# Patch embedding, rotary self-attention and a soft mixture of experts

A Trainium2 kernel in raw Bass, and a series of changes to it. Each change is traced through the code, then its result is given.

The kernel embeds image patches in nine 128-row tiles, joins them with text rows, runs attention over 32 batches of 113 tokens, and then routes all tokens through 64 experts with 32 slots each. Every engine has its own instruction stream. In attention, each step `b` works on up to six batches at once: it normalises batch `b + 3`, projects `b + 2`, turns `b + 1`, scores `b`, finishes `b - 1` and adds the residual of `b - 2`. The embedding is woven into steps -4 to 0, with its sums in four PSUM tensors `acc` and its results in `emb_sb` and the DRAM tensor `emb`. Buffers held in pairs alternate by the parity of the batch, and counting semaphores such as `xn_ok`, `q_ok`, `qmax_ok` and `h2_ok` order each write against the reads before and after it.

## The inputs

The reference program's inputs, by name, type and shape:

~~~text
x: float32 [32, 96, 96, 3]
txt: float32 [32, 77, 256]
L0_tok_W: float32 [256, 768]
L0_tok_b: float32 [256]
L0_attn_Wq: float32 [256, 256]
L0_attn_Wk: float32 [256, 256]
L0_attn_Wv: float32 [256, 256]
L0_attn_Wo: float32 [256, 256]
L0_ffn_phi_w: float32 [2048, 256]
L0_ffn_phi_b: float32 [2048]
L0_ffn_expert_w: float32 [64, 256, 256]
L0_ffn_expert_b: float32 [64, 256]
~~~

## The kernel

This version passes the check below. Parts that the changes do not touch are left out, as marked.

~~~python
import numpy as np
import concourse.bass as bass
from concourse import mybir
from contextlib import ExitStack
F32 = mybir.dt.float32
F32R = mybir.dt.float32r
ALU = mybir.AluOpType
ACT = mybir.ActivationFunctionType
AX_X = mybir.AxisListType.X
BATCH, PATCHES, WORDS, C = 32, 36, 77, 256
T = PATCHES + WORDS
TOKENS = BATCH * T
PDIM = 16 * 16 * 3
KP = PDIM // 128
KC = C // 128
HEADS, DH = 16, 16
EXPERTS, SLOTS = 64, 32
E = EXPERTS * SLOTS
EB = E // 128
EPB = 128 // SLOTS
EPS = 1e-5
CLIP_LO, CLIP_HI = -33000.0, 65000.0
GH = 4
GROUPS = HEADS // GH
FULL_TILES = TOKENS // 128
SHORT = TOKENS - FULL_TILES * 128
TILES = FULL_TILES + 1
COMBINE_RING = 4
TG = 4
# ... lines 30 to 35 left out
    def __sub__(self, n):
        return self + -n
# ... lines 38 to 40 left out
def val(n):
    return n if isinstance(n, int) else n.k * n.per + n.rest
def head_of(g, j):
    return 8 * (g // 2) + 2 * j + g % 2
def embed(nc, ctx, lasting, patches, wt, bias_row, emb, loads, identity, ident):
    tiles = BATCH * PATCHES // 128
    BANKS = 4
    turn = {-4: range(0, 1), -3: range(1, 3), -2: range(3, 6), -1: range(6, 8), 0: range(8, tiles)}
    sb = lambda name, shape, dt=F32: ctx.enter_context(nc.sbuf_tensor(f"embed_{name}", shape, dt, side="right"))
    sem = lambda name: lasting.enter_context(nc.semaphore(f"embed_{name}"))
    px = sb("px", [128, tiles, KP, 128])
    wt_sb = sb("wt_sb", [128, KP, C])
    bias = sb("tok_bias", [128, C])
    emb_sb = sb("emb_sb", [128, tiles, C])
    raw = [sb(f"raw{n}", list(hi.shape)) for n, (_, hi, _) in enumerate(loads)]
    with ExitStack() as banks:
        acc = [banks.enter_context(nc.psum_tensor(f"embed_acc{i}", [128, 512], F32)) for i in range(BANKS)]
# ... lines 58 to 65 left out
    emb_out = [sem("emb_out0"), sem("emb_out1"), sem("emb_out2")]
    def sync(sp, b):
        if b == -4:
            for i in range(2):
                part = slice(i * KP // 2, (i + 1) * KP // 2)
                sp.dma_start(wt_sb[:, part], wt[:, part]).then_inc(w_in[i], 16)
                if i == 0:
                    sp.dma_start(px[:, 0], patches[0]).then_inc(px_in[0], 16)
            sp.dma_start(bias[:], bias_row.broadcast_to([128, C])).then_inc(b_in, 16)
            for t in range(1, tiles):
                if t > 2:
                    sp.wait_ge(px_in[t - 2], 16)
                sp.dma_start(px[:, t], patches[t]).then_inc(px_in[t], 16)
                if t >= tiles // 2 and t - tiles // 2 < len(loads):
                    n = t - tiles // 2
                    sp.dma_start(raw[n][:], loads[n][0]).then_inc(raw_in[n], 16)
            return
        for t in turn[b]:
            sp.wait_ge(emb_ready, t + 1)
            sp.dma_start(emb[t * 128:(t + 1) * 128, :], emb_sb[:, t]).then_inc(emb_out[min(t, 2)], 16)
    def scalar(act, b):
        if b == -4:
            act.wait_ge(emb_ready, 1)
            act.dma_start(emb[0:128, :], emb_sb[:, 0]).then_inc(emb_out[0], 16)
        if b == -3:
            for n, (_, hi, _) in enumerate(loads):
                act.wait_ge(raw_in[n], 16)
                nc.scalar.activation(hi[:], raw[n][:], ACT.Copy).then_inc(hi_done, 1)
    def gpsimd(pool, b):
        pass
    def tensor(pe, b):
        if b == -4:
            pe.wait_ge(warm_ok, 1)
            for _ in range(5):
                nc.tensor.matmul(acc[BANKS - 1][:, 0:C], warm[:, 0:128], warm[:], start=True, stop=True)
        for t in turn[b]:
            pe.wait_ge(px_in[t], 16)
            if t >= BANKS:
                pe.wait_ge(emb_ready, t - BANKS + 1)
            for k in range(KP):
                if t == 0 and k % (KP // 2) == 0:
                    pe.wait_ge(w_in[k // (KP // 2)], 16)
                last = nc.tensor.matmul(acc[t % BANKS][:, 0:C], px[:, t, k, :], wt_sb[:, k, :],
                                        start=k == 0, stop=k == KP - 1)
            last.then_inc(mm_done, 1)
        if b == -3:
            pe.wait_ge(ident_in, 16)
        if b > -3 and b + 2 < len(loads):
            pe.wait_ge(lo_done, b + 3)
        if b == 0:
            pe.wait_ge(lo_done, len(loads))
        if b == 0:
            pe.wait_ge(emb_ready, tiles)
    def vector(dve, b):
        if b == -5:
            nc.vector.memset(warm[:], 0.0).then_inc(warm_ok, 1)
            return
        if b == -4:
            dve.wait_ge(b_in, 16)
        for t in turn[b]:
            dve.wait_ge(mm_done, t + 1)
            nc.vector.tensor_tensor(emb_sb[:, t], acc[t % BANKS][:, 0:C], bias[:], ALU.add).then_inc(emb_ready, 1)
            if b == -2:
                n = t - turn[b][0]
                _, hi, lo = loads[n]
                dve.wait_ge(hi_done, n + 1)
                nc.vector.tensor_tensor(lo[:], raw[n][:], hi[:].bitcast(F32), ALU.subtract).then_inc(lo_done, 1)
    return (sync, vector, gpsimd, scalar, tensor), emb_out, px_in[0], ident_in
def attend(nc, ctx, lasting, embedded, emb_out, begun, ident_in, emb, txt, rope_cos, rope_sin, identity, ident, wqk, wv, wo, phi, slot_bias, phi_parts, h2):
    e_sync, e_vector, e_gpsimd, e_scalar, e_tensor = embedded
    (wqk_hi, wqk_lo), (wv_hi, wv_lo), (wo_hi, wo_lo) = wqk, wv, wo
    sb = lambda name, shape, dt=F32: ctx.enter_context(nc.sbuf_tensor(f"attend_{name}", shape, dt))
    pb = lambda name, shape: ctx.enter_context(nc.psum_tensor(f"attend_{name}", shape, F32))
    sem = lambda name: lasting.enter_context(nc.semaphore(f"attend_{name}"))
    h_in = [sb(f"h_in{i}", [T, C]) for i in range(2)]
    h_res = [sb(f"h_res{i}", [T, C]) for i in range(2)]
    h_out = [sb(f"h_out{i}", [T, C]) for i in range(2)]
# ... lines 143 to 148 left out
    xt_lo = [sb(f"xt_lo{i}", [128, KC, T], F32R) for i in range(2)]
    rope_a, rope_b = sb("rope_a", [T, 2 * HEADS, DH]), sb("rope_b", [T, 2 * HEADS, DH])
    stack = [sb(f"stack{i}", [T, 2, HEADS, 32]) for i in range(2)]
    qt = [sb(f"qt{i}", [128, GROUPS, T]) for i in range(2)]
    kt = [sb(f"kt{i}", [128, GROUPS, T]) for i in range(2)]
    qmax = sb("qmax", [128, GROUPS, T])
    vp = [sb(f"vp{i}", [T, HEADS, 32]) for i in range(2)]
    prob_t = sb("prob_t", [T, GH, GROUPS, T])
    ot_sb = sb("ot_sb", [128, GROUPS, T])
    rz = sb("rz", [T, GROUPS, GH])
    on = sb("on", [T, GROUPS, GH, DH])
    ont_hi = sb("ont_hi", [128, KC, T], F32R)
    ont_lo = sb("ont_lo", [128, KC, T], F32R)
    phi_hi, phi_lo = phi_parts
    phi_raw, phi_drop = sb("phi_raw", [128, KC, E]), sb("phi_drop", [128, E])
    PIECES = 4
# ... lines 165 to 175 left out
    HALF = GROUPS // 2
# ... lines 177 to 193 left out
    def wait_for(eng, which, n):
        if not isinstance(n, int) or n > 0:
            eng.wait_ge(which, val(n))
    def steps(eng, step, enter, follow, last=BATCH + 2):
        def straight(b):
            step(b, lambda n: (b + n) // 2, b % 2, [0 <= b + n < BATCH for n in (3, 2, 1, 0, -1, -2)])
        for b in range(-3, 5):
            if b <= 0:
                enter(eng, b)
            straight(b)
        with eng.Fori(0, (BATCH - 8) // 2) as k:
            for c in (5, 6):
                step(Count(k, 2, c), lambda n, c=c: Count(k, 1, (c + n) // 2), c % 2, [True] * 6)
        for b in range(BATCH - 3, last):
            straight(b)
            follow(eng, b)
    def sync(sp, follow):
        def load(dst, ld, b, par):
            sp.dma_start(dst[par][0:PATCHES, :], emb[bass.ds(val(b * PATCHES), PATCHES), :]).then_inc(ld[par], 16)
            sp.dma_start(dst[par][PATCHES:T, :], txt[bass.ds(val(b * WORDS), WORDS), :]).then_inc(ld[par], 16)
        e_sync(sp, -4)
        def step(b, half, par, flags):
            normalises, projects, turns, scores, finishes, adds = flags
            if normalises and (not isinstance(b, int) or b + 5 < BATCH):
                sp.wait_ge(xn_ok, val(b + 4))
                load(h_in, h_ld, b + 5, 1 - par)
            if adds:
                sp.wait_ge(h2_ok, val(b - 1))
                sp.dma_start(h2[bass.ds(val((b - 2) * T), T), :], h_out[par][:]).then_inc(h2_out[par], 16)
            if scores:
                load(h_res, hr_ld, b, par)
        for b in range(-3, 3):
            if b == -1:
                sp.dma_start(phi_drop[:], phi[0:1, 1].broadcast_to([128, E])).then_inc(phi_in, 16)
                sp.dma_start(phi_raw[:, 0], phi[:, 0]).then_inc(phi_in, 16)
                sp.dma_start(phi_raw[0:112, 1], phi[1:113, 1]).then_inc(phi_in, 16)
                sp.dma_start(phi_raw[112:127, 1], phi[113:128, 1]).then_inc(phi_in, 16)
                sp.dma_start(phi_raw[127:128, 1], slot_bias).then_inc(phi_in, 16)
            if b <= 0:
                e_sync(sp, b)
            if b == -2:
                sp.wait_ge(emb_out[1], 16)
            if b == 0:
                sp.wait_ge(emb_out[2], 16 * (BATCH * PATCHES // 128 - 2))
            step(b, None, b % 2, [0 <= b + n < BATCH for n in (3, 2, 1, 0, -1, -2)])
        with sp.Fori(0, (BATCH - 8) // 2) as k:
            for c in (3, 4):
# ... lines 241 to 244 left out
    def vector(dve, follow, rest):
        e_vector(dve, -5)
        nc.vector.memset(eps[:], EPS)
        nc.vector.memset(power[:], -0.5).then_inc(consts, 1)
        for i in range(2):
            nc.vector.memset(vp[i][:], 0.0).then_inc(values_clear, 1)
        dve.wait_ge(values_clear, 2)
        for i in range(2):
            nc.vector.memset(vp[i][:, :, DH:DH + 1], 1.0).then_inc(pads_ok, 1)
        def finish(b):
            dve.wait_ge(o_ps_ok, val(b))
            nc.vector.reciprocal(rz[:], o_ps[:, :, :, DH]).then_inc(rz_ok, 1)
            dve.wait_ge(rz_ok, val(b))
            wait_for(dve, ont_ps_ok, b - 1)
            nc.vector.tensor_tensor(on[:], o_ps[:, :, :, 0:DH],
                                    rz[:].unsqueeze(3).broadcast_to([T, GROUPS, GH, DH]),
                                    ALU.mult).then_inc(on_ok, 1)
        def add(b, half, par, turns):
            dve.wait_ge(wo_ok, val(b - 1))
            dve.wait_ge(v_ok, val(b + 2) if turns else BATCH)
            dve.wait_ge(hr_ld[par], val(32 * (half(-2) + 1)))
            if not isinstance(b, int) or b >= 4:
                dve.wait_ge(h2_out[par], val(16 * half(-2)))
            nc.vector.tensor_tensor(h_out[par][:], wo_ps, h_res[par][:], ALU.add).then_inc(h2_ok, 1)
        def low(b, normalises):
            dve.wait_ge(ont_hi_ok, val(b))
            dve.wait_ge(xt_hi_ok, val(b + 4) if normalises else BATCH)
            nc.vector.tensor_tensor(ont_lo[:], ont_ps, ont_hi[:].bitcast(F32), ALU.subtract).then_inc(ont_lo_ok, 1)
        def step(b, half, par, flags):
            normalises, projects, turns, scores, finishes, adds = flags
            if scores:
                dve.wait_ge(score_ok, val(b + 1))
                nc.vector.tensor_reduce(stack[par][:, 0, :, DH].rearrange("p (g j) -> p j g", j=GH),
                                        p_score[:, :, 0:GROUPS * T].rearrange("p j (g t) -> p j g t", t=T),
                                        AX_X, ALU.max, negate=True).then_inc(max_ok, 1)
            if finishes:
                finish(b)
            if adds:
                add(b, half, par, turns)
            if normalises:
                dve.wait_ge(h_ld[1 - par], val(32 * (half(3) + 1)))
                nc.vector.bn_stats(stats[:], h_in[1 - par][:]).then_inc(stats_ok, 1)
                dve.drain()
                nc.vector.bn_aggr(mv[:], stats[:]).then_inc(mv_ok, 1)
                dve.wait_ge(rstd_ok, val(b + 4))
                wait_for(dve, xt_ps_ok, b + 2)
                nc.vector.tensor_scalar(xn[1 - par][:], h_in[1 - par][:], mv[:, 0:1], rstd[:], ALU.subtract,
# ... lines 292 to 308 left out
            if finishes:
                low(b, normalises)
            if normalises:
                dve.wait_ge(xt_hi_ok, val(b + 4))
                nc.vector.tensor_tensor(xt_lo[1 - par][:], xt_ps, xt_hi[1 - par][:].bitcast(F32),
                                        ALU.subtract).then_inc(xt_lo_ok, 1)
        dve.wait_ge(stack_clear, 4)
        e_vector(dve, -4)
        steps(dve, step, lambda dve, b: b == 0 and e_vector(dve, b), follow, BATCH)
        rest(lambda: finish(BATCH), lambda b: add(b + 2, lambda n: (b + 2 + n) // 2, b % 2, False), lambda: low(BATCH, False))
    def gpsimd(pool, follow):
        for i in range(2):
            nc.gpsimd.memset(stack[i][:], 0.0).then_inc(stack_clear, 1)
        pool.wait_ge(stack_clear, 2)
        for i in range(2):
            nc.gpsimd.memset(stack[i][:, 1, :, DH:DH + 1], 1.0).then_inc(stack_clear, 1)
        pool.wait_ge(consts, 1)
        pool.wait_ge(stack_clear, 4)
        def step(b, half, par, flags):
            normalises, projects, turns, scores, finishes, adds = flags
            if normalises:
                pool.wait_ge(mv_ok, val(b + 4))
                nc.gpsimd.tensor_tensor(mv[:, 1:2], mv[:, 1:2], eps[:], ALU.add).then_inc(var_ok, 1)
                pool.wait_ge(var_ok, val(b + 4))
                nc.gpsimd.tensor_tensor(rstd[:], mv[:, 1:2], power[:], ALU.pow).then_inc(rstd_ok, 1)
            if projects:
                pool.wait_ge(rope_ok, val(b + 3))
                if scores:
                    pool.wait_ge(qmax_ps_ok, val(b + 1))
                by_parity = lambda t, s: t[:, HEADS * s:HEADS * (s + 1)].rearrange("p (a j e) d -> p a j e d", j=GH, e=2)
                for s in range(2):
                    for e in range(2):
                        dst = stack[par][:, s].rearrange("p (a e j) r -> p a e j r", e=2, j=GH)[:, :, e, :, 0:DH]
                        nc.gpsimd.tensor_tensor(dst, by_parity(rope_a, s)[:, :, :, e], by_parity(rope_b, s)[:, :, :, e],
                                                ALU.add).then_inc(stack_ok, 1)
            if isinstance(b, int) and 0 <= b < PIECES:
                pool.wait_ge(phi_in, 80)
                i = b
                rows = slice(0, 128 if i < PIECES // KC else 127)
                part = slice(i * KC * E // PIECES % E, i * KC * E // PIECES % E + KC * E // PIECES)
                nc.gpsimd.tensor_tensor(piece(phi_raw, i)[rows], piece(phi_raw, i)[rows], phi_drop[rows, part],
                                        ALU.subtract).then_inc(phi_sub_ok, 1)
            if isinstance(b, int) and 1 <= b <= PIECES:
                i = b - 1
                pool.wait_ge(phi_hi_ok, i + 1)
                nc.gpsimd.tensor_tensor(piece(phi_lo, i), piece(phi_raw, i), piece(phi_hi, i).bitcast(F32),
                                        ALU.subtract).then_inc(phi_lo_ok, 1)
        e_gpsimd(pool, -4)
        steps(pool, step, e_gpsimd, follow)
    def scalar(act, follow, rest):
        act.wait_ge(begun, 16)
        act.dma_start(ident[:], identity).then_inc(ident_in, 16)
        for b in range(2):
            act.dma_start(h_in[b][PATCHES:T, :], txt[b * WORDS:(b + 1) * WORDS, :]).then_inc(h_ld[b], 16)
        act.dma_start(cos[:], rope_cos).then_inc(tables_in, 16)
        act.dma_start(sin[:], rope_sin).then_inc(tables_in, 16)
        act.wait_ge(pads_ok, 2)
        def exp_half(b, i):
            act.wait_ge(shifted_ok, val(b + 1))
            wait_for(act, pv_ok, b)
            part = slice(HALF * i, HALF * (i + 1))
            nc.scalar.activation(prob_t[:, :, part, :], p_score[:, :, HALF * T * i:HALF * T * (i + 1)].rearrange(
                "p j (g t) -> p j g t", t=T), ACT.Exp, scale=DH ** -0.5).then_inc(exp_ok, 1)
        def keep_values(b):
            act.wait_ge(pv_ok, val(b))
            wait_for(act, o_ps_ok, b - 1)
            nc.scalar.activation(ot_sb[:], ot_ps, ACT.Copy).then_inc(ot_ok, 1)
        def high(b, normalises):
            act.wait_ge(ont_ps_ok, val(b))
            act.wait_ge(xt_ps_ok, val(b + 4) if normalises else BATCH)
            wait_for(act, wo_ok, b - 1)
            nc.scalar.activation(ont_hi[:], ont_ps, ACT.Copy).then_inc(ont_hi_ok, 1)
        def step(b, half, par, flags):
            normalises, projects, turns, scores, finishes, adds = flags
            if finishes:
                keep_values(b)
            if turns:
                act.wait_ge(q_ps_ok, val(b + 2))
                wait_for(act, score_ok, b)
                nc.scalar.activation(qt[1 - par][:], p_q[:, :, 0:T], ACT.Copy).then_inc(q_ok, 1)
                act.wait_ge(v_ps_ok, val(b + 2))
                wait_for(act, wo_ok, b - 1)
                wait_for(act, pv_ok, b)
                nc.scalar.activation(vp[1 - par][:, :, 0:DH], v_ps.rearrange("p (h d) -> p h d", d=DH),
                                     ACT.Copy).then_inc(v_ok, 1)
            if scores:
                act.wait_ge(qmax_ps_ok, val(b + 1))
                wait_for(act, shifted_ok, b)
                nc.scalar.activation(qmax[:], p_q[:, :, 0:T], ACT.Copy).then_inc(qmax_ok, 1)
            if turns:
                act.wait_ge(k_ps_ok, val(b + 2))
                wait_for(act, shifted_ok, b)
                nc.scalar.activation(kt[1 - par][:], p_k[:, :, 0:T], ACT.Copy).then_inc(k_ok, 1)
            if scores:
                exp_half(b, 0)
                exp_half(b, 1)
            if finishes:
                high(b, normalises)
            if normalises:
                act.wait_ge(xt_ps_ok, val(b + 4))
                wait_for(act, v_ps_ok, b + 2)
                nc.scalar.activation(xt_hi[1 - par][:], xt_ps, ACT.Copy).then_inc(xt_hi_ok, 1)
            if isinstance(b, int) and 1 <= b <= PIECES:
                i = b - 1
                act.wait_ge(phi_sub_ok, i + 1)
                nc.scalar.activation(piece(phi_hi, i), piece(phi_raw, i), ACT.Copy).then_inc(phi_hi_ok, 1)
        e_scalar(act, -4)
        act.wait_ge(emb_out[0], 16)
        for b in range(2):
            act.dma_start(h_in[b][0:PATCHES, :], emb[b * PATCHES:(b + 1) * PATCHES, :]).then_inc(h_ld[b], 16)
        steps(act, step, e_scalar, follow, BATCH)
        rest(lambda: keep_values(BATCH), lambda: high(BATCH, False))
    def tensor(pe, follow, ahead, rest):
        pe.wait_ge(pads_ok, 2)
        def score(par):
            for g in range(GROUPS):
                for j in range(GH):
                    rows = slice(32 * j, 32 * j + DH)
                    last = nc.tensor.matmul(p_score[:, j, g * T:(g + 1) * T], qt[par][rows, g, :], kt[par][rows, g, :],
                                            start=True, stop=True)
            last.then_inc(score_ok, 1)
        def shifted_score(par):
            for g in range(GROUPS):
                for j in range(GH):
                    rows = slice(32 * j, 32 * j + DH + 1)
                    last = nc.tensor.matmul(p_score[:, j, g * T:(g + 1) * T], kt[par][rows, g, :], qmax[rows, g, :],
                                            start=True, stop=True)
            last.then_inc(shifted_ok, 1)
        def turn_stack(out, par, s, done):
            for g in range(GROUPS):
                last = nc.tensor.transpose(out[:, g, 0:T], stack[par][:, s, GH * g:GH * (g + 1), :], ident[0:T, 0:T])
            last.then_inc(done, 1)
# ... lines 441 to 445 left out
        def split_product(out, hi, lo, w_hi, w_lo, terms=range(3)):
            for n in terms:
                a, w = ((hi, w_hi), (hi, w_lo), (lo, w_hi))[n]
                for k in range(KC):
                    last = nc.tensor.matmul(out, a[:, k, :], w[:, k, :], start=n == 0 and k == 0,
                                            stop=n == 2 and k == KC - 1)
            return last
        def turn_values(b, turns):
            pe.wait_ge(ot_ok, val(b))
            pe.wait_ge(rope_ok, val(b + 2) if turns else BATCH)
            for g in range(GROUPS):
                last = nc.tensor.transpose(p_qk[:, 128 * g:128 * g + 128], ot_sb[:, g, :], ident[:, :])
            last.then_inc(o_ps_ok, 1)
        def project_out(b):
            pe.wait_ge(ont_lo_ok, val(b - 1))
            split_product(wo_ps, ont_hi, ont_lo, wo_hi, wo_lo).then_inc(wo_ok, 1)
        def turn_back(b, turns):
            pe.wait_ge(on_ok, val(b))
            wait_for(pe, h2_ok, b - 1)
            pe.wait_ge(v_ok, val(b + 2) if turns else BATCH)
            for k in range(KC):
                last = nc.tensor.transpose(ont_ps[:, k, :], on[:].rearrange("p g j d -> p (g j d)")[:, 128 * k:128 * k + 128],
                                           ident[0:T, 0:T])
            last.then_inc(ont_ps_ok, 1)
        def step(b, half, par, flags):
            normalises, projects, turns, scores, finishes, adds = flags
            if scores:
                pe.wait_ge(q_ok, val(b + 1))
                pe.wait_ge(k_ok, val(b + 1))
                wait_for(pe, exp_ok, 2 * b)
# ... lines 476 to 478 left out
            if turns:
                pe.wait_ge(stack_ok, val(4 * (b + 2) - 2))
                wait_for(pe, qmax_ok, b)
                turn_stack(p_q, 1 - par, 0, q_ps_ok)
                pe.wait_ge(xt_lo_ok, val(b + 3) if projects else BATCH)
                wait_for(pe, ont_lo_ok, b - 1)
                split_product(v_ps, xt_hi[1 - par], xt_lo[1 - par], wv_hi, wv_lo).then_inc(v_ps_ok, 1)
            if adds:
                project_out(b)
            if scores:
                pe.wait_ge(max_ok, val(b + 1))
                pe.wait_ge(q_ok, val(b + 2) if turns else BATCH)
                turn_stack(p_q, par, 0, qmax_ps_ok)
            if turns:
                pe.wait_ge(stack_ok, val(4 * (b + 2)))
                wait_for(pe, ot_ok, b)
                turn_stack(p_k, 1 - par, 1, k_ps_ok)
            if projects:
                pe.wait_ge(xt_lo_ok, val(b + 3))
                if finishes:
                    pe.wait_ge(on_ok, val(b))
                else:
                    wait_for(pe, rope_ok, b + 2)
                split_product(p_qk[:], xt_hi[par], xt_lo[par], wqk_hi, wqk_lo, (0,))
            if scores:
                pe.wait_ge(qmax_ok, val(b + 1))
                shifted_score(par)
            if projects:
                split_product(p_qk[:], xt_hi[par], xt_lo[par], wqk_hi, wqk_lo, (1, 2)).then_inc(qk_ok, 1)
            if finishes:
                turn_back(b, turns)
            if isinstance(b, int) and b == BATCH - 1:
                ahead()
            if normalises:
                pe.wait_ge(xn_ok, val(b + 4))
                wait_for(pe, h2_ok, b - 1)
                wait_for(pe, v_ok, b + 2)
                for k in range(KC):
                    last = nc.tensor.transpose(xt_ps[:, k, :], xn[1 - par][:, 128 * k:128 * k + 128], ident[0:T, 0:T])
                last.then_inc(xt_ps_ok, 1)
            if scores:
                if turns:
                    pe.wait_ge(k_ok, val(b + 2))
                pe.wait_ge(v_ok, val(b + 1))
                for g in range(GROUPS):
                    pe.wait_ge(exp_ok, val(2 * b + g // HALF + 1))
# ... lines 525 to 530 left out
def slots(nc, ctx, h2, phi, phi_raw, ident, ct_dram, ebias, wexp, w_slots, out, weights_split, attended):
# ... lines 532 to 534 left out
    sb = lambda name, shape, dt=F32: ctx.enter_context(nc.sbuf_tensor(f"slots_{name}", shape, dt))
    pb = lambda name, shape: ctx.enter_context(nc.psum_tensor(f"slots_{name}", shape, F32))
    sem = lambda name: ctx.enter_context(nc.semaphore(f"slots_{name}"))
    RING = 2 * TG
    NB = 4
    XB = EXPERTS // NB
    UNITS = EB // 2
    PER = UNITS // TG
    CT_STORES = 2 * EPB
    LAST = TILES - 1
# ... lines 545 to 547 left out
    with ExitStack() as sums:
        sums_bias = sums.enter_context(nc.sbuf_tensor("sums_bias", [128, EB, 2, C], F32))
# ... lines 550 to 553 left out
    with ExitStack() as first:
        group = [first.enter_context(nc.sbuf_tensor(f"slots_disp{i}", [128, EXPERTS, SLOTS], F32)) for i in range(TG, 0, -1)]
# ... lines 556 to 576 left out
    WRING = len(w)
# ... lines 578 to 587 left out
    QUARTERS = 128 // SHORT
# ... lines 589 to 610 left out
    def wait_for(eng, which, n):
        if not static(n) or n > 0:
            eng.wait_ge(which, val(n))
    def steps(eng, step, first=1):
        for t in range(first, TG + 1):
            step(t, lambda n: (t + n) // 2, t)
        with eng.Fori(0, (LAST - TG) // RING - 1) as k:
            for c in range(TG + 1, TG + 1 + RING):
                step(Count(k, RING, c), lambda n, c=c: Count(k, TG, (c + n) // 2), c)
        for t in range(LAST - RING + 1, LAST + 1):
            step(t, lambda n: (t + n) // 2, t)
# ... lines 622 to 636 left out
    def sums(t, c):
        if static(t) and t < 1:
            return []
        return [(2 * (t - 1) + i, PER * ((c - 1) % TG) + i) for i in range(PER)]
    def own_sums(t):
        return static(t) and t == LAST
    def summed_before(t, c):
        return 2 * t - 2 - 2 * ((c - 1) % TG)
    FINAL = PER * LAST
# ... lines 646 to 673 left out
        def step(t, half, c):
            if static(t) and t < -1:
                return
            if not static(t) or t + 3 < TILES:
                sp.wait_ge(x_ok, val(t + 2))
                load(t + 3, (c + 3) % 2)
            if static(t) and t == LAST:
                sp.wait_ge(logit_ok, NB * TILES)
                for i in range(2 * KC):
                    load_expert(i)
                sp.wait_ge(sum_ok, FINAL)
                for i in range(2 * KC, WRING):
                    load_expert(i)
            if not static(t) or t >= 1:
                store(t - 1, (c + 1) % 2)
# ... lines 689 to 719 left out
    def vector(dve, attend):
# ... lines 721 to 776 left out
        def step(t, half, c, after=(lambda: None, lambda: None)):
            live, nxt, ahead = flags(t)
            rows = rows_of(t)
            for b in range(2):
                dispatch_in(t, c, rows, b)
                after[b]()
            if static(t) and t == 1:
                short_sum()
            else:
                combine_sum(t - 1, c + 1, rows_of(t - 1))
            if nxt:
                low_turned(t + 1)
            dispatch_in(t, c, rows, 2)
            dispatch_in(t, c, rows, 3)
            if ahead:
                norm(t + 2, c % 2, rows_of(t + 2), half(2))
            if static(t) and t == LAST:
                dve.wait_ge(disp_ok, LAST)
                for i in range(2):
                    dve.wait_ge(dexp_ok, 2 * LAST + i + 1)
                    nc.vector.reduce_sum(dsum[:, 0, nhalf(i)], disp[c % RING][:, nhalf(i), :], AX_X).then_inc(dsum_ok, 1)
                    dve.wait_ge(dsum_ok, LAST + i + 1)
                    nc.vector.reciprocal(dsum[:, 1, nhalf(i)], dsum[:, 0, nhalf(i)]).then_inc(drec_ok, 1)
                keep_sum(*sums(t, c)[0])
            combine_max(t, c, rows)
            if ahead:
                norm_end(t + 2, c % 2, rows_of(t + 2))
            if static(t) and t == LAST:
                keep_sum(*sums(t, c)[1])
                return
            dispatch_sum(t, c, rows)
            for s, u in sums(t, c) if own_sums(t) else []:
                keep_sum(s, u)
# ... lines 810 to 819 left out
        def rest(finish, add, low):
            experts, slots_ = EXPERTS // QUARTERS, SLOTS // QUARTERS
            dve.wait_ge(logit_ok, NB // 2)
            nc.vector.reduce_max(dmax[:, 0:experts], logits[:, bank(2), :], AX_X).then_inc(dmax_ok, NB)
            dve.wait_ge(dmax_ok, NB)
            nc.vector.tensor_tensor(short_disp, logits[:, bank(2), :],
                                    dmax[:, 0:experts].unsqueeze(2).broadcast_to([128, experts, SLOTS]),
                                    ALU.subtract).then_inc(dsub_ok, NB)
            finish()
            low_turned(1)
            norm(2, 0, 128, 1)
            dve.wait_ge(copied_ok, NB)
            nc.vector.reduce_max(cmax[:, 0:slots_], short_comb, AX_X).then_inc(cmax_ok, 1)
            norm_end(2, 0, 128)
            add(BATCH - 2)
            dve.wait_ge(dexp_ok, 2)
            nc.vector.reduce_sum(dsum[:, 0, 0:experts], short_disp, AX_X).then_inc(dsum_ok, 1)
            dve.wait_ge(dsum_ok, 1)
            nc.vector.reciprocal(dsum[:, 1, 0:experts], dsum[:, 0, 0:experts]).then_inc(drec_ok, 1)
            step(1, lambda n: (1 + n) // 2, 1, (low, lambda: add(BATCH - 1)))
# ... lines 840 to 842 left out
        def gather(u):
# ... lines 844 to 846 left out
            dve.wait_ge(add_ok, min(FINAL - UNITS + u + 1, FINAL - 2))
            nc.vector.tensor_tensor(part, p_sum[u % 2][:], part, ALU.add).then_inc(last_ok, 1)
            dve.wait_ge(last_ok, u + 1)
            nc.vector.tensor_scalar(part, part, CLIP_LO, CLIP_HI, ALU.max, ALU.min).then_inc(clip_ok, 1)
# ... lines 851 to 861 left out
        def add_bias(i):
            dve.wait_ge(y_ps_ok, i + 1)
            wait_for(dve, y_lo_ok, i - 1)
            nc.vector.tensor_tensor(y[i % 2], p_y[i % 2], eb[:, i], ALU.add).then_inc(y_ok, 1)
        for u in range(UNITS):
            gather(u)
# ... lines 868 to 871 left out
            if u >= 4:
                add_bias(2 * u - 8)
                add_bias(2 * u - 7)
        def finish(n, turn, c, rows):
            dve.wait_ge(mm_ok, val(n + 1))
            dve.wait_ge(res_ld[c], val(16 * (turn + 1)))
            if not static(n) or n >= 2:
                dve.wait_ge(st[c % 2], val(16 * (2 * turn + c // 2)))
            nc.vector.tensor_tensor(o[c % 2][0:rows], p_o[c % 2][0:rows, 0:C], h_res[c][0:rows], ALU.add).then_inc(half_ok, 1)
            dve.wait_ge(half_ok, val(n + 1))
            nc.vector.tensor_tensor(o[c % 2][0:rows], p_o[c % 2][0:rows, C:2 * C], o[c % 2][0:rows], ALU.add).then_inc(o_ok, 1)
        def low_weights(n, c, rows):
            dve.wait_ge(hi_ok, val(n + 1))
# ... lines 885 to 888 left out
        for i in range(2 * UNITS - 8, EB):
            add_bias(i)
            if i >= EB - 4 and i % 2:
                low_weights((i - EB + 3) // 2, (i - EB + 3) // 2, 128)
        def low_part(n, turn, c, rows):
            if not static(n) or n >= 2:
                low_weights(n, c, rows)
# ... lines 896 to 899 left out
    def gpsimd(pool, attend):
        def begin():
            pool.wait_ge(consts, 1)
            nc.gpsimd.memset(part_sum[0][:, 0, 0:1], 0.0).then_inc(add_ok, UNITS)
        def add_sum(s, u):
            pool.wait_ge(acc_ok, val(s + 1))
            pool.wait_ge(add_ok, val(s - UNITS + 1))
            part = xacc[:, 2 * u:2 * u + 2, :]
            nc.gpsimd.tensor_tensor(part, part, part_sum[u % 2][:], ALU.add).then_inc(add_ok, 1)
        def step(t, half, c):
            live, nxt, ahead = flags(t)
            rows = rows_of(t)
            units = [] if own_sums(t) or static(t) and t <= TG else sums(t, c)
            if ahead:
                pool.wait_ge(mv_ok, val(t + 3))
                nc.gpsimd.tensor_tensor(mv[0:128, 1:2], mv[0:128, 1:2], eps[0:128], ALU.add).then_inc(var_ok, 1)
                pool.wait_ge(var_ok, val(t + 3))
                nc.gpsimd.tensor_tensor(rstd[0:128], mv[0:128, 1:2], power[0:128], ALU.pow).then_inc(rstd_ok, 1)
            if units:
                add_sum(*units[0])
            last = static(t) and t == LAST
            if last:
                for i in range(2):
                    pool.wait_ge(drec_ok, LAST + i + 1)
# ... lines 924 to 940 left out
            elif live:
# ... lines 942 to 955 left out
                nc.gpsimd.tensor_tensor(m, m, csum[0:rows, 1].unsqueeze(2).broadcast_to([rows, SLOTS, EXPERTS]),
                                        ALU.mult).then_inc(comb_ok, 1)
        def follow(pool, b):
            lead(pool, b, BATCH - 3, begin)
            t = b - BATCH + 1
# ... lines 961 to 964 left out
        def deviation(u):
            part = slice(2 * u, 2 * u + 2)
            pool.wait_ge(e_mv_ok, 2 * u + 2)
            nc.gpsimd.tensor_scalar(e_mv[:, part, 1], e_mv[:, part, 1], EPS, None, ALU.add).then_inc(e_var_ok, 1)
            pool.wait_ge(e_var_ok, u + 1)
            nc.gpsimd.tensor_tensor(e_rstd[:, part], e_mv[:, part, 1], e_power[:, part], ALU.pow).then_inc(e_rstd_ok, 1)
        def low_part(i):
            pool.wait_ge(y_hi_ok, i + 1)
            nc.gpsimd.tensor_tensor(y_lo[:, i], y[i % 2], y_hi[:, i].bitcast(F32), ALU.subtract).then_inc(y_lo_ok, 1)
        for u in range(UNITS):
            deviation(u)
# ... lines 976 to 978 left out
        for i in range(2 * UNITS - 10, EB):
            low_part(i)
        def send(n, turn, c, rows):
            t = 0 if static(n) and n == FULL_TILES else n + 1
            pool.wait_ge(o_ok, val(n + 1))
# ... lines 984 to 986 left out
        pool.wait_ge(st[1], 16 * (TILES // 2))
    def scalar(act, attend):
        def keep_short():
            act.wait_ge(ct_ps_ok, 4)
            nc.scalar.activation(ct[0][:, :, 0:SHORT].rearrange("p (q i) w -> p i q w", q=QUARTERS),
                                 p_turn[0][:].rearrange("p i (q w) -> p i q w", q=QUARTERS), ACT.Copy).then_inc(ct_ok, 4)
        def keep_quarter(t, par, half, q):
            if static(t) and t == 0:
# ... lines 995 to 1000 left out
            nc.scalar.activation(ct[par][:, 4 * q:4 * q + 4, 0:rows_of(t)], p_turn[q % 2][:, :, 0:rows_of(t)],
                                 ACT.Copy).then_inc(ct_ok, 1)
        def keep_sum(s, u):
            act.wait_ge(sum_ok, val(s + 1))
# ... lines 1005 to 1060 left out
        def rest(keep_values, high):
            act.wait_ge(xt_ps_ok, 1)
            nc.scalar.activation(short_x[:], p_turn[0][:, 0:KC, 0:SHORT], ACT.Copy).then_inc(xt_hi_ok, 1)
            keep_values()
            nc.scalar.activation(x[0][:], xn[0][:, 0:C], ACT.Copy).then_inc(kept_ok, 1)
            act.wait_ge(xt_ps_ok, 2)
            nc.scalar.activation(xt_hi[:], p_turn[0][:, 0:KC], ACT.Copy).then_inc(xt_hi_ok, 1)
            act.wait_ge(dsub_ok, NB)
            nc.scalar.activation(short_disp, short_disp, ACT.Exp).then_inc(dexp_ok, 2)
            act.wait_ge(logit_ok, NB)
            nc.scalar.activation(short_comb, logits[:, bank(3), :].rearrange("p n s -> p (n s)").rearrange(
                "p (n s) -> p s n", s=SLOTS // QUARTERS), ACT.Copy).then_inc(copied_ok, NB)
            act.wait_ge(csub_ok, 2)
            nc.scalar.activation(short_comb, short_comb, ACT.Exp).then_inc(cexp_ok, 2)
            high()
# ... lines 1076 to 1118 left out
    def tensor(pe, attend):
# ... lines 1120 to 1191 left out
        def step(t, half, c):
            live, nxt, ahead = flags(t)
            nrows = rows_of(t + 1)
            if nxt:
                turn_x(t, c, nrows)
            early = static(t) and t <= TG
            if nxt and early:
                multiply_logits(t, nrows, range(NB))
            multiply_group(t, c)
            woven = nxt and not early
            if not static(t) or t >= 1:
                turn_weights(t - 1, c + 1, 0)
                turn_weights(t - 1, c + 1, 1)
                for q in (2, 3):
                    if woven:
                        multiply_logits(t, nrows, [q - 2])
                    turn_weights(t - 1, c + 1, q)
            if woven:
                multiply_logits(t, nrows, [2, 3])
# ... lines 1211 to 1217 left out
        def rest(turn_values, project_out, turn_back):
            short_logits(2, lambda q, w: w[:, 512 * q:512 * (q + 1)])
            turn_x(0, 0, 128)
            turn_values()
            short_logits(3, lambda q, w: w.rearrange("p (n s) -> p n s", s=SLOTS)[:, :, SLOTS // QUARTERS * q:SLOTS // QUARTERS * (q + 1)])
            project_out(BATCH - 2)
            multiply_logits(0, 128, [0])
            turn_back()
            multiply_logits(0, 128, [1])
            project_out(BATCH - 1)
            multiply_logits(0, 128, [2, 3])
# ... lines 1229 to 1231 left out
        def products(u):
# ... lines 1233 to 1238 left out
            add_products(u, last_group, TILES + (u >= UNITS // 2)).then_inc(sum_ok, 1)
        def turn(i):
            pe.wait_ge(tanh_ok, i // 2 + 1)
            if i < 2:
# ... lines 1243 to 1295 left out
def program(nc, patches, txt, wt, tok_b, wqk, wv, wo, phi, phi_b, wexp, ebias, rope_cos, rope_sin, identity, out):
    emb = nc.dram_tensor("emb", (BATCH * PATCHES, C), F32, kind="Internal").ap()
    h2 = nc.dram_tensor("h2", (TOKENS, C), F32, kind="Internal").ap()
    ct = nc.dram_tensor("combine_t", (TILES * 128, EB, 128), F32, kind="Internal").ap()
    def parts(ctx, name, shape):
        return [ctx.enter_context(nc.sbuf_tensor(f"{name}_{part}", shape, F32R)) for part in ("hi", "lo")]
    with (nc.sbuf_tensor("ident", [128, 128], F32) as ident, ExitStack() as whole):
        with ExitStack() as shared:
            phi_parts = parts(shared, "phi", [128, KC, E])
        w_slots = [whole.enter_context(nc.sbuf_tensor(f"expert_w{i}", [128, EPB, KC, C], F32))[:] for i in range(2 * KC)]
        with ExitStack() as first:
            wqk_parts = parts(first, "wqk", [128, KC, 2 * C])
            wv_parts = parts(first, "wv", [128, KC, C])
            wo_parts = parts(first, "wo", [128, KC, C])
            embedded, emb_out, begun, ident_in = embed(nc, first, whole, patches, wt, tok_b, emb,
                                      [(wqk, *wqk_parts), (wv, *wv_parts), (wo, *wo_parts)], identity, ident)
            attended, weights_split, ends, phi_raw = attend(nc, first, whole, embedded, emb_out, begun, ident_in, emb, txt, rope_cos,
                                                   rope_sin, identity, ident, wqk_parts, wv_parts, wo_parts, phi, phi_b,
                                                   phi_parts, h2)
        routed = slots(nc, whole, h2, phi_parts, phi_raw, ident, ct, ebias, wexp, w_slots, out, weights_split, ends)
        with nc.Block() as block:
            a_sync, a_vector, a_gpsimd, a_scalar, a_tensor = attended
            s_sync, s_vector, s_gpsimd, s_scalar, s_tensor = routed
# ... lines 1319 to 1333 left out
def kernel(x, txt, L0_tok_W, L0_tok_b, L0_attn_Wq, L0_attn_Wk, L0_attn_Wv, L0_attn_Wo, L0_ffn_phi_w, L0_ffn_phi_b,
# ... lines 1335 to 1360 left out
    args = {n: nc.dram_tensor(n, v.shape, mybir.dt.from_np(v.dtype), kind="ExternalInput").ap() for n, v in arrays.items()}
    out = nc.dram_tensor("out", (TOKENS, C), F32, kind="ExternalOutput").ap()
# ... lines 1363 to 1366 left out
~~~

## The check

Each version is built for the chip and then run in the instruction-level simulator with its race detector on. The run must end, and the outputs must be finite and agree with the reference within bounds. A version can fail by a data race (a PSUM bank conflict among them), a semaphore race, a deadlock, NaN or inf, wrong values, a read of memory that it has not written, or a refusal by the build. The simulator fills memory that was never written with NaN and refuses most reads of bytes that still belong to an earlier tile.

## Change 1, to the kernel above

~~~diff
--- before.py
+++ after.py
@@ -45,7 +45,7 @@
 def embed(nc, ctx, lasting, patches, wt, bias_row, emb, loads, identity, ident):
     tiles = BATCH * PATCHES // 128
     BANKS = 4
-    turn = {-4: range(0, 1), -3: range(1, 3), -2: range(3, 6), -1: range(6, 8), 0: range(8, tiles)}
+    turn = {-4: range(0, 1), -3: range(1, 3), -2: range(3, 6), -1: range(6, tiles), 0: range(0)}
     sb = lambda name, shape, dt=F32: ctx.enter_context(nc.sbuf_tensor(f"embed_{name}", shape, dt, side="right"))
     sem = lambda name: lasting.enter_context(nc.semaphore(f"embed_{name}"))
     px = sb("px", [128, tiles, KP, 128])
@@ -116,7 +116,7 @@
             pe.wait_ge(lo_done, len(loads))
         if b == 0:
             pe.wait_ge(emb_ready, tiles)
-    def vector(dve, b):
+    def vector(dve, b, first_rows=None):
         if b == -5:
             nc.vector.memset(warm[:], 0.0).then_inc(warm_ok, 1)
             return
@@ -124,15 +124,18 @@
             dve.wait_ge(b_in, 16)
         for t in turn[b]:
             dve.wait_ge(mm_done, t + 1)
+            if t == 0:
+                first_rows(acc[0], bias)
             nc.vector.tensor_tensor(emb_sb[:, t], acc[t % BANKS][:, 0:C], bias[:], ALU.add).then_inc(emb_ready, 1)
             if b == -2:
                 n = t - turn[b][0]
                 _, hi, lo = loads[n]
                 dve.wait_ge(hi_done, n + 1)
                 nc.vector.tensor_tensor(lo[:], raw[n][:], hi[:].bitcast(F32), ALU.subtract).then_inc(lo_done, 1)
-    return (sync, vector, gpsimd, scalar, tensor), emb_out, px_in[0], ident_in
-def attend(nc, ctx, lasting, embedded, emb_out, begun, ident_in, emb, txt, rope_cos, rope_sin, identity, ident, wqk, wv, wo, phi, slot_bias, phi_parts, h2):
+    return (sync, vector, gpsimd, scalar, tensor), emb_out, px_in[0], ident_in, (emb_sb, emb_ready)
+def attend(nc, ctx, lasting, embedded, emb_out, begun, ident_in, first_tile, emb, txt, rope_cos, rope_sin, identity, ident, wqk, wv, wo, phi, slot_bias, phi_parts, h2):
     e_sync, e_vector, e_gpsimd, e_scalar, e_tensor = embedded
+    emb_sb, emb_ready = first_tile
     (wqk_hi, wqk_lo), (wv_hi, wv_lo), (wo_hi, wo_lo) = wqk, wv, wo
     sb = lambda name, shape, dt=F32: ctx.enter_context(nc.sbuf_tensor(f"attend_{name}", shape, dt))
     pb = lambda name, shape: ctx.enter_context(nc.psum_tensor(f"attend_{name}", shape, F32))
@@ -231,6 +234,8 @@
                 sp.dma_start(phi_raw[127:128, 1], slot_bias).then_inc(phi_in, 16)
             if b <= 0:
                 e_sync(sp, b)
+            if b == -3:
+                sp.wait_ge(emb_out[0], 16)
             if b == -2:
                 sp.wait_ge(emb_out[1], 16)
             if b == 0:
@@ -313,7 +318,9 @@
                 nc.vector.tensor_tensor(xt_lo[1 - par][:], xt_ps, xt_hi[1 - par][:].bitcast(F32),
                                         ALU.subtract).then_inc(xt_lo_ok, 1)
         dve.wait_ge(stack_clear, 4)
-        e_vector(dve, -4)
+        def first_rows(acc, bias):
+            nc.vector.tensor_tensor(h_in[0][0:PATCHES, :], acc[0:PATCHES, 0:C], bias[0:PATCHES], ALU.add).then_inc(h_ld[0], 16)
+        e_vector(dve, -4, first_rows)
         steps(dve, step, lambda dve, b: b == 0 and e_vector(dve, b), follow, BATCH)
         rest(lambda: finish(BATCH), lambda b: add(b + 2, lambda n: (b + 2 + n) // 2, b % 2, False), lambda: low(BATCH, False))
     def gpsimd(pool, follow):
@@ -412,10 +419,9 @@
                 i = b - 1
                 act.wait_ge(phi_sub_ok, i + 1)
                 nc.scalar.activation(piece(phi_hi, i), piece(phi_raw, i), ACT.Copy).then_inc(phi_hi_ok, 1)
+        act.wait_ge(emb_ready, 1)
+        act.dma_start(h_in[1][0:PATCHES, :], emb_sb[PATCHES:2 * PATCHES, 0]).then_inc(h_ld[1], 16)
         e_scalar(act, -4)
-        act.wait_ge(emb_out[0], 16)
-        for b in range(2):
-            act.dma_start(h_in[b][0:PATCHES, :], emb[b * PATCHES:(b + 1) * PATCHES, :]).then_inc(h_ld[b], 16)
         steps(act, step, e_scalar, follow, BATCH)
         rest(lambda: keep_values(BATCH), lambda: high(BATCH, False))
     def tensor(pe, follow, ahead, rest):
@@ -1307,9 +1313,9 @@
             wqk_parts = parts(first, "wqk", [128, KC, 2 * C])
             wv_parts = parts(first, "wv", [128, KC, C])
             wo_parts = parts(first, "wo", [128, KC, C])
-            embedded, emb_out, begun, ident_in = embed(nc, first, whole, patches, wt, tok_b, emb,
+            embedded, emb_out, begun, ident_in, first_tile = embed(nc, first, whole, patches, wt, tok_b, emb,
                                       [(wqk, *wqk_parts), (wv, *wv_parts), (wo, *wo_parts)], identity, ident)
-            attended, weights_split, ends, phi_raw = attend(nc, first, whole, embedded, emb_out, begun, ident_in, emb, txt, rope_cos,
+            attended, weights_split, ends, phi_raw = attend(nc, first, whole, embedded, emb_out, begun, ident_in, first_tile, emb, txt, rope_cos,
                                                    rope_sin, identity, ident, wqk_parts, wv_parts, wo_parts, phi, phi_b,
                                                    phi_parts, h2)
         routed = slots(nc, whole, h2, phi_parts, phi_raw, ident, ct, ebias, wexp, w_slots, out, weights_split, ends)
~~~

The last embedding tile moves to an earlier step, VectorE writes the first batch's patch rows into `h_in[0]` itself, and the second batch's rows come from `emb_sb`. Two things are to be checked: whether `h_ld[0]` and `h_ld[1]` reach 32 only when both halves of `h_in` have landed, and whether the tile sums in `acc` are read before `tensor` reuses their PSUM banks.

ScalarE's queue loads the text rows of `h_in[0]` and `h_in[1]`, and each DMA adds 16 to its `h_ld`. `first_rows` writes `h_in[0][0:PATCHES, :]` and adds 16 to `h_ld[0]`. Behind `act.wait_ge(emb_ready, 1)` a DMA copies `emb_sb[PATCHES:2 * PATCHES, 0]` and adds 16 to `h_ld[1]`. VectorE waits for `32 * (half(3) + 1)`, which is 32 at steps -3 and -2, so both writers must be complete. SP's first load, rows 72 to 107 of `emb`, has its own new wait for `emb_out[0]`.

`first_rows` reads `acc[0]` just before tile 0's addition, which raises `emb_ready` to 1. The Trainium skill's PSUM page calls VectorE's queue strict FIFO, so that count covers both reads. Tiles 4 and 8 reuse `acc[0]` behind `emb_ready` 1 and 5, the additions of tiles 0 and 4.

At `b == 0` `tensor` waits for `emb_ready` 9, which includes tile 8, and `score` first writes `p_score` in that step. The stores of tiles 2 to 8 still bring `emb_out[2]` to 112, the count SP awaits.

Verdict: it passes the check.

Result: the version passed the check.

## Change 2, on top of change 1

~~~diff
--- before.py
+++ after.py
@@ -155,6 +155,7 @@
     qt = [sb(f"qt{i}", [128, GROUPS, T]) for i in range(2)]
     kt = [sb(f"kt{i}", [128, GROUPS, T]) for i in range(2)]
     qmax = sb("qmax", [128, GROUPS, T])
+    maxima = sb("maxima", [T, GH, 32])
     vp = [sb(f"vp{i}", [T, HEADS, 32]) for i in range(2)]
     prob_t = sb("prob_t", [T, GH, GROUPS, T])
     ot_sb = sb("ot_sb", [128, GROUPS, T])
@@ -279,11 +280,17 @@
             normalises, projects, turns, scores, finishes, adds = flags
             if scores:
                 dve.wait_ge(score_ok, val(b + 1))
-                nc.vector.tensor_reduce(stack[par][:, 0, :, DH].rearrange("p (g j) -> p j g", j=GH),
+                nc.vector.tensor_reduce(maxima[:, :, DH:DH + GROUPS],
                                         p_score[:, :, 0:GROUPS * T].rearrange("p j (g t) -> p j g t", t=T),
                                         AX_X, ALU.max, negate=True).then_inc(max_ok, 1)
             if finishes:
                 finish(b)
+            if scores:
+                dve.wait_ge(qmax_ps_ok, val(b + 1))
+                dve.wait_ge(q_ok, val(b + 1))
+                wait_for(dve, shifted_ok, b)
+                nc.vector.tensor_tensor(qmax[:], qt[par][:], p_q[:, 0, 0:T].unsqueeze(1).broadcast_to([128, GROUPS, T]),
+                                        ALU.add).then_inc(qmax_ok, 1)
             if adds:
                 add(b, half, par, turns)
             if normalises:
@@ -317,7 +324,7 @@
                 dve.wait_ge(xt_hi_ok, val(b + 4))
                 nc.vector.tensor_tensor(xt_lo[1 - par][:], xt_ps, xt_hi[1 - par][:].bitcast(F32),
                                         ALU.subtract).then_inc(xt_lo_ok, 1)
-        dve.wait_ge(stack_clear, 4)
+        dve.wait_ge(stack_clear, 3 + 2 * GROUPS)
         def first_rows(acc, bias):
             nc.vector.tensor_tensor(h_in[0][0:PATCHES, :], acc[0:PATCHES, 0:C], bias[0:PATCHES], ALU.add).then_inc(h_ld[0], 16)
         e_vector(dve, -4, first_rows)
@@ -328,9 +335,11 @@
             nc.gpsimd.memset(stack[i][:], 0.0).then_inc(stack_clear, 1)
         pool.wait_ge(stack_clear, 2)
         for i in range(2):
-            nc.gpsimd.memset(stack[i][:, 1, :, DH:DH + 1], 1.0).then_inc(stack_clear, 1)
+            for g in range(GROUPS):
+                nc.gpsimd.memset(stack[i][:, 1, GH * g:GH * (g + 1), DH + g:DH + g + 1], 1.0).then_inc(stack_clear, 1)
+        nc.gpsimd.memset(maxima[:], 0.0).then_inc(stack_clear, 1)
         pool.wait_ge(consts, 1)
-        pool.wait_ge(stack_clear, 4)
+        pool.wait_ge(stack_clear, 3 + 2 * GROUPS)
         def step(b, half, par, flags):
             normalises, projects, turns, scores, finishes, adds = flags
             if normalises:
@@ -341,7 +350,7 @@
             if projects:
                 pool.wait_ge(rope_ok, val(b + 3))
                 if scores:
-                    pool.wait_ge(qmax_ps_ok, val(b + 1))
+                    pool.wait_ge(k_ps_ok, val(b + 1))
                 by_parity = lambda t, s: t[:, HEADS * s:HEADS * (s + 1)].rearrange("p (a j e) d -> p a j e d", j=GH, e=2)
                 for s in range(2):
                     for e in range(2):
@@ -398,10 +407,6 @@
                 wait_for(act, pv_ok, b)
                 nc.scalar.activation(vp[1 - par][:, :, 0:DH], v_ps.rearrange("p (h d) -> p h d", d=DH),
                                      ACT.Copy).then_inc(v_ok, 1)
-            if scores:
-                act.wait_ge(qmax_ps_ok, val(b + 1))
-                wait_for(act, shifted_ok, b)
-                nc.scalar.activation(qmax[:], p_q[:, :, 0:T], ACT.Copy).then_inc(qmax_ok, 1)
             if turns:
                 act.wait_ge(k_ps_ok, val(b + 2))
                 wait_for(act, shifted_ok, b)
@@ -436,7 +441,7 @@
         def shifted_score(par):
             for g in range(GROUPS):
                 for j in range(GH):
-                    rows = slice(32 * j, 32 * j + DH + 1)
+                    rows = slice(32 * j, 32 * j + DH + GROUPS)
                     last = nc.tensor.matmul(p_score[:, j, g * T:(g + 1) * T], kt[par][rows, g, :], qmax[rows, g, :],
                                             start=True, stop=True)
             last.then_inc(shifted_ok, 1)
@@ -494,7 +499,7 @@
             if scores:
                 pe.wait_ge(max_ok, val(b + 1))
                 pe.wait_ge(q_ok, val(b + 2) if turns else BATCH)
-                turn_stack(p_q, par, 0, qmax_ps_ok)
+                nc.tensor.transpose(p_q[:, 0, 0:T], maxima[:], ident[0:T, 0:T]).then_inc(qmax_ps_ok, 1)
             if turns:
                 pe.wait_ge(stack_ok, val(4 * (b + 2)))
                 wait_for(pe, ot_ok, b)
~~~

The negated maxima go to a new tile `maxima`, are transposed once, and are added to `qt` by VectorE to form `qmax`. Two things are to be checked: whether the ones in `stack` make each group's product pick only its own row `DH + g`, and whether `qt`, `p_q` and `stack` stay unchanged until their last readers finish, now that GpSimd waits on `k_ps_ok`.

GpSimd sets 1.0 in `stack[i][:, 1]` for heads `GH * g:GH * (g + 1)` at column `DH + g` only. After `turn_stack`, group g of `kt` has its single one among the pad rows at `32 * j + DH + g`. The transpose puts all four groups' maxima on rows `32 * j + DH` to `32 * j + DH + 3` of `p_q[:, 0]`, and the addition lays them on zero rows of `qt`. The 20 contracted rows thus give the product minus the group's own maximum. `stack_clear` reaches 2 + 8 + 1 = 11, as awaited.

VectorE reads `qt[par]` and `p_q` behind `q_ok` and `qmax_ps_ok` at `b + 1`. TensorE's next write of `p_q`, in step `b + 1`, comes after its wait for `qmax_ok` at `b + 1`, and ScalarE's rewrite of that `qt` waits for the `q_ps_ok` this write raises.

GpSimd at step `b` overwrites batch `b`'s `stack`, whose only readers are now the two `turn_stack` calls of step `b - 1`. The one for `p_k` comes second, and TensorE completes in program order, so `k_ps_ok` at `b + 1` covers both.

Verdict: it passes the check.

Result: the version passed the check.

## Change 3, on top of change 2

~~~diff
--- before.py
+++ after.py
@@ -427,7 +427,7 @@
         act.wait_ge(emb_ready, 1)
         act.dma_start(h_in[1][0:PATCHES, :], emb_sb[PATCHES:2 * PATCHES, 0]).then_inc(h_ld[1], 16)
         e_scalar(act, -4)
-        steps(act, step, e_scalar, follow, BATCH)
+        steps(act, step, lambda act, b: b == -2 and e_scalar(act, -3), follow, BATCH)
         rest(lambda: keep_values(BATCH), lambda: high(BATCH, False))
     def tensor(pe, follow, ahead, rest):
         pe.wait_ge(pads_ok, 2)
~~~

ScalarE's rounding of the attention weights, the `e_scalar(act, -3)` call, moves from before its step -3 to before its step -2. Two things are to be checked: whether `hi_done` still reaches each count VectorE waits for without a cycle through `lo_done` and `xt_hi_ok`, and whether the calls of `e_scalar` no longer made would have issued no instruction.

`scalar` in `embed` raises `hi_done` three times at `b == -3`, waiting only for `raw_in`, whose loads SP issues at -4. The call now follows ScalarE's step -3. There only `normalises` is true, so that step waits for `xt_ps_ok` at 1, copies `xt_hi` and raises `xt_hi_ok`.

`xt_ps_ok` 1 comes from TensorE's step -3 behind `xn_ok` 1. `tensor` waits for `lo_done` only when `b > -3`, and `vector` waits for `hi_done` only at `b == -2`, so the first normalisation needs neither. Then `hi_done` reaches 3 ahead of ScalarE's step -2, VectorE's three subtractions raise `lo_done` to 3, and TensorE's waits for 1, 2 and 3 at -2, -1 and 0 are met. `wqk`, `wv` and `wo` are guarded by those same counts. No circle closes.

`scalar` has two branches, `b == -4` and `b == -3`. The version it starts from entered it at -3, -2, -1 and 0, and the last three match neither branch. The direct `e_scalar(act, -4)` call remains. Each instruction is still issued exactly once.

Verdict: it passes the check.

Result: the version passed the check.

## Change 4, on top of change 2

~~~diff
--- before.py
+++ after.py
@@ -427,7 +427,7 @@
         act.wait_ge(emb_ready, 1)
         act.dma_start(h_in[1][0:PATCHES, :], emb_sb[PATCHES:2 * PATCHES, 0]).then_inc(h_ld[1], 16)
         e_scalar(act, -4)
-        steps(act, step, e_scalar, follow, BATCH)
+        steps(act, step, lambda act, b: e_scalar(act, b - 1), follow, BATCH)
         rest(lambda: keep_values(BATCH), lambda: high(BATCH, False))
     def tensor(pe, follow, ahead, rest):
         pe.wait_ge(pads_ok, 2)
~~~

ScalarE's entry callback now calls `e_scalar` with `b - 1`, so each entry from -3 to 0 runs the embedding part of the step before. Two things are to be checked: whether every store that `e_scalar` issues to `emb` is complete before a load that relies on `emb_out[0]` reads it, and whether `hi_done` is raised in time for VectorE's and TensorE's waits.

The direct call `e_scalar(act, -4)` stores `emb_sb[:, 0]` to `emb[0:128, :]` and adds 16 to `emb_out[0]`. The callback first runs at b = -3 and calls `e_scalar(act, b - 1)`, which is -4 again: the same branch, the same 128 rows, another 16. The only wait between the two stores is `act.wait_ge(emb_ready, 1)`, already met. The Trainium skill's DMA page says that on one queue a later write may finish before an earlier one, and that the completion semaphore is what orders them. Two writes of the same rows of `emb` are therefore in flight with no order, which is a data race.

The bytes are equal, so this overlap alone leaves the same values in `emb`. The count is a second fault: `sp.wait_ge(emb_out[0], 16)` can be met by increments of both stores before the first has landed. The writes clash first, because the second store follows at once while SP's load still needs 16 completions and `xn_ok`.

`hi_done` is sound: `e_scalar(act, -3)` runs before step -2 and waits only for `raw_in`.

Verdict: it fails with a data race.

Result: the version failed with a data race.

~~~text
RaceCondition: Single-core race (core 0)
WRITE(emb) without proper synchronization with prior op WRITE(emb) that updates embed_emb_out0 to 16, but this WRITE only waited on embed_emb_out0 >= 0. Both are SDMA packets (numbered per (queue, engine) ring, over the whole run, in the order their producers registered them): prior is packets on HWDGE queue of Activation (qActDynamicHW) engines 0,1,2,3,4,5,6,7,8,9,10,11,12,13,14,15 (#6 on engine 0); current is packets on HWDGE queue of Activation (qActDynamicHW) engines 0,1,2,3,4,5,6,7,8,9,10,11,12,13,14,15 (#7 on engine 0): same ring (engine 0), but no packet from #6 up to (not including) #7 [cut]
[cut]
~~~

## Change 5, to the kernel above

~~~diff
--- before.py
+++ after.py
@@ -450,6 +450,11 @@
                     last = nc.tensor.matmul(out, a[:, k, :], w[:, k, :], start=n == 0 and k == 0,
                                             stop=n == 2 and k == KC - 1)
             return last
+        def spare_products(b, n):
+            if isinstance(b, int) and b == BATCH - 1:
+                pe.wait_ge(v_ok, BATCH)
+                for _ in range(n):
+                    nc.tensor.matmul(p_row[:, 0, 0:128], ident[:, :], ident[:, :], start=True, stop=True)
         def turn_values(b, turns):
             pe.wait_ge(ot_ok, val(b))
             pe.wait_ge(rope_ok, val(b + 2) if turns else BATCH)
@@ -485,6 +490,7 @@
                 split_product(v_ps, xt_hi[1 - par], xt_lo[1 - par], wv_hi, wv_lo).then_inc(v_ps_ok, 1)
             if adds:
                 project_out(b)
+            spare_products(b, 4)
             if scores:
                 pe.wait_ge(max_ok, val(b + 1))
                 pe.wait_ge(q_ok, val(b + 2) if turns else BATCH)
@@ -500,6 +506,7 @@
                 else:
                     wait_for(pe, rope_ok, b + 2)
                 split_product(p_qk[:], xt_hi[par], xt_lo[par], wqk_hi, wqk_lo, (0,))
+            spare_products(b, 3)
             if scores:
                 pe.wait_ge(qmax_ok, val(b + 1))
                 shifted_score(par)
@@ -509,6 +516,7 @@
                 turn_back(b, turns)
             if isinstance(b, int) and b == BATCH - 1:
                 ahead()
+                spare_products(b, 2)
             if normalises:
                 pe.wait_ge(xn_ok, val(b + 4))
                 wait_for(pe, h2_ok, b - 1)
~~~

At the last attention step that scores, b = 31, TensorE issues nine extra identity matmuls into `p_row[:, 0, 0:128]` at three points, each group behind a wait for `v_ok`. Two things are to be checked: whether `p_row[:, 0, 0:128]` holds no result still to be read at each point, and whether VectorE's and ScalarE's reads of `wo_ps` and `ont_ps` are ordered against matmuls into the same PSUM bank.

PSUM has eight banks. `p_score` needs four, with 452 fp32 for each `j`, and `p_q`, `p_k` and `p_qk` one each; `v_ps`, `wo_ps`, `xt_ps` and `ont_ps` share the last, `p_row`. The cross waits show this sharing: `add` waits for `v_ok` before reading `wo_ps`, and `turn_back` waits for `h2_ok` before writing `ont_ps`. At b = 31 `v_ok` 32 closes `v_ps`, and the `ont_lo_ok` 30 in `project_out` closes the previous `ont_ps`. At the first two points the unread result in that bank is `wo_ps`.

`project_out(31)` raises `wo_ok` to 30, and four spare matmuls follow at once. Three more follow the `qmax_ps_ok` turn. None waits for `h2_ok`. VectorE's `add` is released by the same `wo_ok` 30 and reads `wo_ps` on 113 partitions while TensorE writes all 128.

TensorE first learns of that read in `turn_back`, which waits for `h2_ok` 30 after both groups. The Trainium skill's PSUM page makes any two engines on one bank and quadrant a collision, whichever columns they touch. VectorE's read of `wo_ps` therefore races the spare matmuls.

Verdict: it fails with a data race.

Result: the version failed with a data race.

~~~text
PsumBankConflict: PSUM bank conflict (core 0): DVE READ(attend_p_row) and the earlier PE WRITE(attend_p_row) both use PSUM bank 7, partitions 0-31, and nothing orders them: the earlier instruction is PE instruction #2766 and engine DVE is only synchronized with PE instructions through #2755. Two engines may not access one 2048-byte PSUM bank within the same 32-partition quadrant at the same time, reads included and whether or not their bytes overlap (here partitions 0-127 on PE and 0-112 on DVE): the bank is one single-ported RAM per partition and the hardware does not arbitrate. On trn2 the NEFF runs to completion and NRT reports TRAINIUM_NC_ERROR_TYPE_PSUM_COLLISION (NRT_EXEC_COMPLETED_WITH_ERR, code 1004), a colliding read can return corrupted data and a colliding Activation or DVE write is mostly dropped; measured for every pairing of a PE write, an Activation read or write and a DVE read or write in one block, clean across quadrants and across banks. Order the two with a semaphore wait, or put them on different banks. (neuron-cc's scheduler fences such pairs, in a pass concourse does not run; Tile serializes the accesses to each PSUM bank.)
[cut]
~~~

## Change 6, on top of change 2

~~~diff
--- before.py
+++ after.py
@@ -407,6 +407,10 @@
                 wait_for(act, pv_ok, b)
                 nc.scalar.activation(vp[1 - par][:, :, 0:DH], v_ps.rearrange("p (h d) -> p h d", d=DH),
                                      ACT.Copy).then_inc(v_ok, 1)
+            if scores:
+                act.wait_ge(qmax_ps_ok, val(b + 1))
+                wait_for(act, shifted_ok, b)
+                nc.scalar.activation(qmax[:], p_q[:, :, 0:T], ACT.Copy).then_inc(qmax_ok, 1)
             if turns:
                 act.wait_ge(k_ps_ok, val(b + 2))
                 wait_for(act, shifted_ok, b)
@@ -441,7 +445,7 @@
         def shifted_score(par):
             for g in range(GROUPS):
                 for j in range(GH):
-                    rows = slice(32 * j, 32 * j + DH + GROUPS)
+                    rows = slice(32 * j, 32 * j + DH + 1)
                     last = nc.tensor.matmul(p_score[:, j, g * T:(g + 1) * T], kt[par][rows, g, :], qmax[rows, g, :],
                                             start=True, stop=True)
             last.then_inc(shifted_ok, 1)
~~~

ScalarE again copies `p_q` into `qmax` and raises `qmax_ok`, beside VectorE's addition, and `shifted_score` contracts `DH + 1` rows instead of `DH + GROUPS`. Two things are to be checked: whether the writes of `qmax` are ordered so that `qmax_ok` at `b + 1` means the final values, and whether the contracted rows include row `DH + g` for every group.

At step 0 the transpose of `maxima` raises `qmax_ps_ok` to 1. ScalarE's new copy waits for exactly that, since `wait_for(act, shifted_ok, b)` emits nothing at b = 0, and reads `p_q[:, :, 0:T]`. VectorE's addition waits for `qmax_ps_ok` 1 and `q_ok` 1 and reads `p_q[:, 0, 0:T]`. `q_ok` comes from the copies into `qt`, which ScalarE issues before this one. Neither engine waits for the other's read.

Both instructions read `p_q[:, 0, 0:T]` on 128 partitions, hence the same bank and quadrants. The Trainium skill's PSUM page counts two different engines there as a collision, reads included. The race is on `p_q`, before either result reaches `qmax`.

Their writes are a second fault. Both fill `qmax` and both raise `qmax_ok`, so TensorE's wait for 1 is met by whichever ends first. The contracted rows are a third: of the pad rows `DH + 1` keeps row `DH` only, while the ones of groups 1 to 3 stand on rows `DH + 1` to `DH + 3`. `shifted_score` issues only after `qmax_ok`, so the bank conflict comes first.

Verdict: it fails with a data race.

Result: the version failed with a data race.

~~~text
PsumBankConflict: PSUM bank conflict (core 0): DVE READ(attend_p_q) and the earlier Activation READ(attend_p_q) both use PSUM bank 4, partitions 0-31, and nothing orders them: the earlier instruction is Activation instruction #19 and engine DVE is only synchronized with Activation instructions through #17. Two engines may not access one 2048-byte PSUM bank within the same 32-partition quadrant at the same time, reads included and whether or not their bytes overlap (here partitions 0-127 on Activation and 0-127 on DVE): the bank is one single-ported RAM per partition and the hardware does not arbitrate. On trn2 the NEFF runs to completion and NRT reports TRAINIUM_NC_ERROR_TYPE_PSUM_COLLISION (NRT_EXEC_COMPLETED_WITH_ERR, code 1004), a colliding read can return corrupted data and a colliding Activation or DVE write is mostly dropped; measured for every pairing of a PE write, an Activation read or write and a DVE read or write in one block, clean across quadrants and across banks. Order the two with a semaphore wait, or put them on different banks. (neuron-cc's scheduler fences such pairs, in a pass concourse does not run; Tile serializes the accesses to each PSUM bank.)
[cut]
~~~
